# A change to a kernel

A Trainium2 kernel in raw Bass. Each change is traced through the code before it is run; then its result is given, and at the end why.

## The inputs

From the reference program:

~~~python
kernel_name = 'mk_audio_tower_d1_tok_audfeat512_r4_c9ef6a'
~~~

The reference program's inputs, by name, type and shape:

~~~text
x: float32 [32, 375, 128]
L0_tok_weight: float32 [128, 384]
L0_tok_bias: float32 [128]
L0_attn_W_qk: float32 [128, 128]
L0_attn_W_v: float32 [128, 128]
L0_attn_b_v: float32 [128]
L0_ffn_gate_weight: float32 [128, 16]
L0_ffn_w1: float32 [16, 128, 128]
L0_ffn_b1: float32 [16, 128]
L0_ffn_w2: float32 [16, 128, 128]
L0_ffn_b2: float32 [16, 128]
~~~

## The kernel

This version passes the check below. Parts that the changes do not touch are left out, as marked.

~~~python
from contextlib import ExitStack
import concourse.bass as bass
from concourse import mybir
F32 = mybir.dt.float32
BF16 = mybir.dt.bfloat16
I32 = mybir.dt.int32
U32 = mybir.dt.uint32
ALU = mybir.AluOpType
ACT = mybir.ActivationFunctionType
AX_X = mybir.AxisListType.X
# ... lines 11 to 21 stand in the diff
    B, NTOK, D = x.shape
    CTX = w_tok.shape[1] // D
    S = NTOK - CTX + 1
    E = w_gate.shape[1]
    CAP = S // E * 2
    TILES = -(-S // P)
    SP = TILES * P
    LAST = S - (TILES - 1) * P
    LASTX = NTOK - (TILES - 1) * P
    G = P // E
    GROUPS = B // G
    SLOTS = G * CAP
    ROUNDS = -(-CAP // 8)
    LAST_SLOTS = SLOTS - 2 * P
    PAIRS = E // 2
    NF = GROUPS * PAIRS
# ... lines 38 to 40 left out
    GELU_C = 0.044715
    GELU_S = 0.7978845608028654
    RSQRT_MAGIC = 1597463007.0 + 0.5 * (2.0 ** 31 - 2.0 ** 23)
    assert TILES == 3 and D == P and G * E == P and SLOTS <= 3 * P and G == PAIRS
    XCOLS = (TILES - 1) * P + P + CTX - 1
    ROWS = [P, P, LAST_SLOTS]
    SW = [P * (t + 1) for t in range(TILES)]
    SO = [0, P, 3 * P]
    out_rows = out.rearrange("b s d -> (b s) d")
    x_rows = x.rearrange("b s d -> (b s) d")
    with ExitStack() as ctx:
        def sb(name, shape, dt=F32):
            return ctx.enter_context(nc.sbuf_tensor(name, shape, dt))
        def sem(name):
            return ctx.enter_context(nc.semaphore(name))
        ident = sb("ident", [P, P])
        dist_bias = sb("dist_bias", [P, TILES, SP])
        w_tok_raw = sb("w_tok_raw", [P, CTX * D])
        w_v_raw = sb("w_v_raw", [P, D])
        b1_raw = sb("b1_raw", [E, D])
        w_tokT = sb("w_tokT", [P, CTX * D])
        w_vT = sb("w_vT", [P, D])
        b1T = sb("b1T", [P, E])
        w_qk_sb = sb("w_qk_sb", [P, D])
        w_gate_sb = sb("w_gate_sb", [P, E])
        bias_raw = sb("bias_raw", [96, (2 + E) * D])
        bias_parts = sb("bias_parts", [96, 2, (2 + E) * D], BF16)
        bias_rows = sb("bias_rows", [96, (2 + E) * D], BF16)
# ... lines 69 to 74 left out
        xn = sb("xn", [P, TILES, D])
        hres = sb("hres", [P, TILES, D])
        xnT = sb("xnT", [P, SP])
        qT = sb("qT", [P, SP])
        v = sb("v", [P, TILES, D])
        probs = sb("probs", [P, 6 * P])
        row_max = sb("row_max", [P, TILES])
        neg_max = sb("neg_max", [P, TILES])
        row_sum = sb("row_sum", [P, TILES])
# ... lines 84 to 92 left out
        xn2T = sb("xn2T", [P, SP])
        r_max = sb("r_max", [P, TILES, 1])
        r_exp = sb("r_exp", [P, TILES, E])
        r_sum = sb("r_sum", [P, TILES, 1])
        aff = sb("aff", [P, TILES, E, G])
        affT = sb("affT", [P, S])
        top_val = sb("top_val", [P, 8 * ROUNDS])
        top_idx = sb("top_idx", [P, 8 * ROUNDS], U32)
        slots = sb("slots", [P, 2, CAP])
        slot_rows = sb("slot_rows", [2 * E, SLOTS])
        tab_idx = sb("tab_idx", [P, TILES, E], I32)
        tab_gate = sb("tab_gate", [P, TILES, E])
        gather_idx = sb("gather_idx", [P, 2, TILES], I32)
        scatter_idx = sb("scatter_idx", [P, TILES, 2], I32)
        gate = sb("gate", [P, TILES, 2])
        half_b1 = sb("half_b1", [P, 2])
        w1_sb = [sb(f"w1_{i}", [P, D]) for i in "ab"]
# ... lines 110 to 128 stand in the diff
        vec_setup = sem("vec_setup")
        weights_transposed = sem("weights_transposed")
        weights_ready = sem("weights_ready")
        x_loaded = sem("x_loaded")
        x_transposed = sem("x_transposed")
        xT_copied = sem("xT_copied")
        conv_done = sem("conv_done")
        relu_done = sem("relu_done")
        x_vec = sem("x_vec")
        x_stats = sem("x_stats")
        h_kept = sem("h_kept")
# ... lines 140 to 145 left out
        b2_ready = sem("b2_ready")
        vec_split = sem("vec_split")
        pool_split = sem("pool_split")
        xn_ready = sem("xn_ready")
        xn_transposed = sem("xn_transposed")
        xnT_copied = sem("xnT_copied")
        q_done = sem("q_done")
        q_copied = sem("q_copied")
        v_done = sem("v_done")
        s_done = sem("s_done")
        max_ready = sem("max_ready")
        exp_done = sem("exp_done")
# ... lines 158 to 162 left out
        rows_stored = sem("rows_stored")
# ... lines 164 to 171 left out
        t_vec = sem("t_vec")
        slots_ready = sem("slots_ready")
        slots_stored = sem("slots_stored")
        slots_loaded = sem("slots_loaded")
        tab_transposed = sem("tab_transposed")
        tab_ready = sem("tab_ready")
        gather_idx_ready = [sem(f"gather_idx_ready_{i}") for i in "ab"]
        pair_ready = sem("pair_ready")
        table_ready = sem("table_ready")
        gathered = [sem(f"gathered_{i}") for i in "ab"]
        scattered = [sem(f"scattered_{i}") for i in "ab"]
        w1_loaded = [sem(f"w1_loaded_{i}") for i in "ab"]
        w2_loaded = [sem(f"w2_loaded_{i}") for i in "ab"]
        xg_transposed = sem("xg_transposed")
        xgT_copied = sem("xgT_copied")
        ffn1_done = sem("ffn1_done")
        u_copied = sem("u_copied")
        u_squared = sem("u_squared")
        gelu_in_ready = sem("gelu_in_ready")
        tanh_done = sem("tanh_done")
        hid_ready = sem("hid_ready")
        ffn2_done = sem("ffn2_done")
        y_ready = sem("y_ready")
# ... lines 195 to 201 stand in the diff
                    x=j if lo < B else None,
                    a=j - 1 if 1 <= lo <= B else None,
                    c=j - 2 if 2 <= lo <= B + 1 else None,
                    r=j - 3 if 3 <= lo <= B + 2 else None,
# ... lines 206 to 220 stand in the diff
                    with eng.Fori(lo, hi) as j:
                        one(j, lo)
        def split_bias(eng, cols, done, ready):
            raw, rows = bias_raw[:, cols], bias_rows[:, cols]
            p1, p2 = (bias_parts[:, k, cols] for k in range(2))
            eng.tensor_copy(p1, raw).then_inc(done, 1)
            eng.wait_ge(done, 1)
            eng.tensor_copy(rows[0:1, :], p1[0:1, :]).then_inc(done, 1)
            eng.wait_ge(done, 2)
            eng.tensor_tensor(raw, raw, p1, ALU.subtract).then_inc(done, 1)
            eng.wait_ge(done, 3)
# ... lines 232 to 241 left out
        def _(sp):
# ... lines 243 to 247 left out
            def store_rows(b, in_group, g):
                for dst, r, src in ((out_rows, b * S, h2), (xn2_rows[g], in_group * S, xn2)):
                    sp.dma_start(dst[bass.ds(r, 2 * P), :].rearrange("(t p) d -> p t d", p=P), src[:, 0:2, :]) \
                        .then_inc(rows_stored, 16)
                    sp.dma_start(dst[bass.ds(r + 2 * P, LAST), :], src[0:LAST, 2, :]).then_inc(rows_stored, 16)
            def step(at):
                def load(weights, buf, loaded, half, used):
                    if at.f is not None:
                        sp.wait_ge(used, at.f * 2 + half + 1)
                    sp.dma_start(buf[half][:, :], weights[bass.ds(at.next_expert + half, 1)]
                                 .rearrange("a d n -> (a d) n")).then_inc(loaded[half], 16)
                if at.r is not None:
                    sp.wait_ge(xn2_ready, at.r + 1)
                    if not first(at.r):
                        sp.wait_ge(rows_stored, at.r * 64)
                    store_rows(at.r, at.r_in_group, at.r_group)
                if at.x is not None and not (isinstance(at.x, int) and at.x == B - 1):
                    sp.wait_ge(x_transposed, at.x + 1)
                    load_x(at.x + 1)
                if at.prepares:
                    load(w1, w1_sb, w1_loaded, 0, ffn1_done)
                    load(w1, w1_sb, w1_loaded, 1, ffn1_done)
                    load(w2, w2_sb, w2_loaded, 0, ffn2_done)
                    load(w2, w2_sb, w2_loaded, 1, ffn2_done)
                if at.t is not None:
# ... lines 273 to 275 left out
                    sp.dma_start(slot_rows[:, :], slots_dram.rearrange("w (e g) s -> (w e) (g s)", g=G)) \
                        .then_inc(slots_loaded, 16)
            load_x(0)
            for dst, src in ((w_tok_raw[:, :], w_tok), (w_v_raw[:, :], w_v), (b1_raw[:, :], b1),
                             (w_qk_sb[:, :], w_qk), (w_gate_sb[:, :], w_gate)):
# ... lines 281 to 290 left out
        def _(pool):
            pool.memset(ident[:, :], 0.0).then_inc(pool_setup, 1)
            pool.iota(slot_base_i[:, :], pattern=[[0, 1]], base=0, channel_multiplier=1).then_inc(pool_setup, 1)
            pool.wait_ge(pool_setup, 2)
            pool.affine_select(out=ident[:, :], in_=ident[:, :], compare_op=ALU.not_equal, fill=1.0, base=0,
                               pattern=[[-1, P]], channel_multiplier=1).then_inc(pool_setup, 1)
            pool.iota(dist_bias[:, :, :], pattern=[[-P, TILES], [1, SP]], base=0, channel_multiplier=-1,
                      allow_small_or_imprecise_dtypes=True).then_inc(pool_setup, 1)
            pool.wait_ge(pool_setup, 4)
            pool.tensor_scalar(dist_bias[:, :, :], dist_bias[:, :, :], SLOPE, None, ALU.mult).then_inc(pool_setup, 1)
            pool.wait_ge(pool_setup, 5)
            pool.affine_select(out=dist_bias[:, :, :], in_=dist_bias[:, :, :], compare_op=ALU.is_ge, fill=NEG, base=0,
                               pattern=[[P, TILES], [-1, SP]], channel_multiplier=1).then_inc(pool_setup, 1)
            pool.wait_ge(pool_setup, 6)
            pool.wait_ge(bias_loaded, 16 * 9)
            split_bias(pool, slice(2 * D, (2 + E) * D), pool_split, b2_ready)
            pool.wait_ge(b2_ready, 1)
            def gather(f, half, g):
                pool.wait_ge(gather_idx_ready[half], f + 1)
                if not first(f):
                    pool.wait_ge(xg_transposed, f * 2 - 1 + half)
                alone(pool)
                for tt in range(TILES):
                    n = ROWS[tt]
                    pool.indirect_dma_start(
                        out=xg[half][0:n, tt, :], out_offset=None, in_=xn2_rows[g],
                        in_offset=bass.IndirectOffsetOnAxis(ap=gather_idx[0:n, half, tt:tt + 1], axis=0)) \
                        .then_inc(gathered[half], 16)
            def scatter(f, half):
                pool.wait_ge(y_ready, f * 2 + half + 1)
                pool.wait_ge(table_ready, f + 1)
                if half:
                    pool.wait_ge(scattered[0], f * 48 + 48)
                elif not first(f):
                    pool.wait_ge(scattered[1], f * 48)
                alone(pool)
                for tt in range(TILES):
                    n = ROWS[tt]
                    pool.indirect_dma_start(
                        out=out_rows,
                        out_offset=bass.IndirectOffsetOnAxis(ap=scatter_idx[0:n, tt, half:half + 1], axis=0),
# ... lines 332 to 350 stand in the diff
        @block.tensor
        def _(pe):
            mm, tr = nc.tensor.matmul, nc.tensor.transpose
            pe.wait_ge(pool_setup, 6)
            pe.wait_ge(consts_loaded, 16 * 5)
            pe.wait_ge(vec_setup, 5)
            for c in range(CTX):
                tr(ps[5][:, c * P:(c + 1) * P], w_tok_raw[:, c * P:(c + 1) * P], ident[:, :])
            tr(ps[6][:, 0:P], w_v_raw[:, :], ident[:, :])
            tr(ps[6][:, P:P + E], b1_raw[:, :], ident[0:E, 0:E]).then_inc(weights_transposed, 1)
            pe.wait_ge(weights_ready, 1)
            def bias(out_ap, col, start):
                return mm(out_ap, ones_bf[:, 0:out_ap.shape[0]], bias_rows[:, col], start=start, stop=False)
            def step(at):
# ... lines 365 to 382 stand in the diff
                    if not (first(f) and half == 0):
                        pe.wait_ge(y_ready, f * 2 + half)
                    for tt in range(TILES):
# ... lines 386 to 397 stand in the diff
                            last = tr(bank[:, off + k * P:off + (k + 1) * P],
                                      probs[:, SO[tt] + k * P:SO[tt] + (k + 1) * P], ident[:, :])
                        if tt > 0:
                            last.then_inc(pT_done, 1)
                if x is not None:
                    pe.wait_ge(x_loaded, x * 32 + 32)
                    if not first(x):
                        pe.wait_ge(relu_done, x)
                    for tt in range(TILES):
                        n = P if tt < TILES - 1 else LASTX
# ... lines 408 to 421 stand in the diff
                    for tt in range(TILES):
                        for k in range(tt + 1):
# ... lines 424 to 434 stand in the diff
                        pe.wait_ge(bias_ready, 1)
                    for tt in range(TILES):
                        tile = ps_x[:, tt * P:(tt + 1) * P]
                        bias(tile, slice(0, D), True)
                        for k in range(CTX):
# ... lines 440 to 445 stand in the diff
                        pe.wait_ge(pT_copied, c * 2 + 2)
                    for tt in range(TILES):
                        bank, off = (ps_s[0], SO[tt]) if tt < 2 else (ps_s[1], 0)
                        last = mm(bank[:, off:off + SW[tt]], qT[:, tt * P:(tt + 1) * P], xnT[:, 0:SW[tt]],
                                  start=True, stop=True)
# ... lines 451 to 457 stand in the diff
                        pe.wait_ge(attn_added, c + 1)
# ... lines 459 to 466 stand in the diff
                        last = mm(ps_v[:, SP + tt * E:SP + (tt + 1) * E], xn2T[:, tt * P:(tt + 1) * P],
                                  w_gate_sb[:, :], start=True, stop=True)
                    last.then_inc(logits_done, 1)
                if t is not None:
                    pe.wait_ge(aff_ready, G * (t + 1))
                    if a is not None:
                        pe.wait_ge(max_ready, a + 1)
                    for tt in range(TILES):
                        n = P if tt < TILES - 1 else LAST
# ... lines 476 to 485 stand in the diff
                    elif c is not None:
                        pe.wait_ge(attn_added, c + 1)
                    for tt in range(TILES):
                        tile = ps_v[:, tt * P:(tt + 1) * P]
# ... lines 490 to 506 stand in the diff
            A = nc.scalar.activation
            act.wait_ge(weights_transposed, 1)
            A(w_tokT[:, :], ps[5][:, 0:CTX * D], ACT.Copy)
            A(w_vT[:, :], ps[6][:, 0:P], ACT.Copy)
            A(b1T[:, :], ps[6][:, P:P + E], ACT.Copy).then_inc(weights_ready, 1)
            def step(at):
# ... lines 513 to 531 stand in the diff
                    if not first(f):
                        act.wait_ge(scattered[half], f * 48)
                    for tt in range(TILES):
                        n = ROWS[tt]
# ... lines 536 to 590 stand in the diff
            V = nc.vector
            V.memset(bias_raw[:, :], 0.0).then_inc(vec_setup, 1)
            V.memset(bias_rows[:, :].bitcast(F32), 0.0).then_inc(vec_setup, 1)
            V.memset(xT[:, NTOK:XCOLS], 0.0).then_inc(vec_setup, 1)
            V.memset(ones_bf[:, :], 1.0).then_inc(vec_setup, 1)
            V.memset(ps_y[:, :], 0.0).then_inc(vec_setup, 1)
            V.memset(mv[:, :, :], 1.0).then_inc(vec_setup, 1)
            dve.wait_ge(pool_setup, 6)
            V.tensor_scalar(slot_base_i[:, :], slot_base_i[:, :], G - 1, None, ALU.bitwise_and).then_inc(vec_setup, 1)
            dve.wait_ge(vec_setup, 7)
            V.tensor_scalar(slot_base[:, :], slot_base_i[:, :], float(S), None, ALU.mult).then_inc(vec_setup, 1)
# ... lines 602 to 605 left out
            def chain(sem_, base):
                count = [0]
                def add(ins):
                    count[0] += 1
                    ins.then_inc(sem_, 1)
                def link(ins, single=False):
                    add(ins)
# ... lines 613 to 615 left out
                return link, add
            def row_stats(link, src, side):
                for tt in range(TILES):
                    last = V.bn_stats(stats[:, side, tt, :], src[:, tt, :])
                link(last, single=True)
                for tt in range(TILES):
                    last = V.bn_aggr(mv[:, side * TILES + tt, :], stats[:, side, tt, :])
                return last
            def step(at):
                x, a, c, r, t, f = at.x, at.a, at.c, at.r, at.t, at.f
                def next_indices(half):
                    if f is not None:
                        dve.wait_ge(gathered[half], f * 48 + 48)
# ... lines 629 to 634 stand in the diff
                        dve.wait_ge(y_ready, f * 2)
                        alone(dve)
                    V.tensor_copy(gate[:, :, :], tab_gate[:, :, bass.ds(at.expert, 2)])
                    V.tensor_scalar(scatter_idx[:, :, :], tab_idx[:, :, bass.ds(at.expert, 2)],
# ... lines 639 to 651 stand in the diff
                        dve.wait_ge(rsqrt_vec, at.j * 9 + i)
                    if i == 0:
                        ins = V.tensor_scalar(nv[:, :], mv[:, :, 1], EPS, -0.5, ALU.add, ALU.mult)
                    elif i == 1:
                        ins = V.tensor_scalar(rstd[:, :].bitcast(U32), nv[:, :].bitcast(U32), -0.5, RSQRT_MAGIC,
                                              ALU.mult, ALU.add)
                    elif i in (2, 6):
                        ins = V.tensor_tensor(sq[:, :], rstd[:, :], rstd[:, :], ALU.mult)
                    elif i in (3, 7):
                        ins = V.scalar_tensor_tensor(sq[:, :], sq[:, :], 1.0 if i == 3 else 3.375, nv[:, :],
                                                     ALU.mult, ALU.mult)
                    elif i == 4:
                        ins = V.scalar_tensor_tensor(sq[:, :], sq[:, :], 5.0 / 3.0, sq[:, :], ALU.add, ALU.mult)
                    else:
                        ins = V.scalar_tensor_tensor(rstd[:, :], sq[:, :], 1.25 if i == 5 else 2.25, rstd[:, :],
                                                     ALU.add, ALU.mult)
                    ins.then_inc(rsqrt_vec, 1)
                def normalise(src, dst, side):
                    for tt in range(TILES):
                        k = side * TILES + tt
                        last = V.tensor_scalar(dst[:, tt, :], src[:, tt, :], mv[:, k, 0:1], rstd[:, k:k + 1],
                                               ALU.subtract, ALU.mult)
                    return last
                norms = x is not None or c is not None
                clink, cadd = chain(c_vec, None if c is None else c * 3)
                rlink, radd = chain(r_vec, None if r is None else r * 3)
                alink, aadd = chain(a_vec, a)
                xlink, xadd = chain(x_vec, x)
# ... lines 680 to 687 stand in the diff
                    dve.wait_ge(pv_done, c + 1)
                    if not first(c):
                        dve.wait_ge(rows_stored, c * 64)
                    for tt in range(TILES):
                        last = V.scalar_tensor_tensor(h2[:, tt, :], ps_v[:, tt * P:(tt + 1) * P],
                                                      row_inv[:, tt:tt + 1], hres[:, tt, :], ALU.mult, ALU.add)
                    last.then_inc(attn_added, 1)
                    dve.wait_ge(attn_added, c + 1)
                    alone(dve)
                if a is not None:
                    V.tensor_copy(hres[:, :, :], h[:, :, :]).then_inc(h_kept, 1)
# ... lines 699 to 713 stand in the diff
                        dve.wait_ge(s_done, a * 2 + 1 + (tt == 2))
                        alone(dve)
                        last = V.tensor_tensor_reduce(
                            out=probs[:, SO[tt]:SO[tt] + SW[tt]], in0=bank[:, off:off + SW[tt]],
                            in1=dist_bias[:, tt, 0:SW[tt]], scale=1.0, scalar=NEG, op0=ALU.add, op1=ALU.max,
                            accum_out=row_max[:, tt:tt + 1])
                    alink(last)
                    V.tensor_scalar(neg_max[:, :], row_max[:, :], -1.0, None, ALU.mult).then_inc(max_ready, 1)
                if norms:
                    if x is not None:
# ... lines 724 to 728 left out
                    rsqrt(2)
                if r is not None:
                    logits = ps_v[:, SP:SP + TILES * E].rearrange("p (a e) -> p a e", a=TILES)
                    dve.wait_ge(logits_done, r + 1)
                    radd(V.tensor_reduce(r_max[:, :, 0], logits, AX_X, ALU.max))
                if norms:
                    rsqrt(3)
                if r is not None:
                    dve.wait_ge(r_vec, r * 3 + 1)
                    V.tensor_tensor(r_exp[:, :, :], logits, r_max[:, :, :].to_broadcast([P, TILES, E]),
# ... lines 739 to 752 stand in the diff
                    radd(V.tensor_reduce(r_sum[:, :, 0], r_exp[:, :, :], AX_X, ALU.add))
                if norms:
                    rsqrt(8)
                if r is not None:
                    dve.wait_ge(r_vec, r * 3 + 2)
                    rlink(V.reciprocal(r_sum[:, :, :], r_sum[:, :, :]))
                    V.tensor_tensor(aff[:, :, :, bass.ds(at.r_in_group, 1)].rearrange("p a e g -> p a (e g)"),
                                    r_exp[:, :, :], r_sum[:, :, :].to_broadcast([P, TILES, E]), ALU.mult) \
                        .then_inc(aff_ready, 1)
                if norms:
                    dve.wait_ge(rsqrt_vec, at.j * 9 + 9)
                if x is not None:
# ... lines 765 to 772 stand in the diff
                    normalise(h2, xn2, 1).then_inc(xn2_ready, 1)
                if t is not None:
                    tlink, tadd = chain(t_vec, t * 18)
                    dve.wait_ge(aff_transposed, t + 1)
                    tlink(V.tensor_copy(affT[:, :], ps_s[1][:, 0:S]))
                    for k in range(ROUNDS):
                        top = top_val[:, 8 * k:8 * k + 8]
                        tlink(V.max(top, affT[:, :]))
                        place = V.max_index(top_idx[:, 8 * k:8 * k + 8], top, affT[:, :])
                        if k < ROUNDS - 1:
                            tadd(place)
                            tlink(V.match_replace(affT[:, :], top, affT[:, :], -1.0))
                        else:
                            tlink(place)
                    if t > 0:
# ... lines 788 to 800 stand in the diff
def kernel(**inputs):
    import numpy as _np
    import concourse.bacc as _bacc
    from concourse import mybir as _mybir
    from concourse.bass_utils import run_bass_kernel_spmd as _run
    nc = _bacc.Bacc("TRN2", target_bir_lowering=False, num_devices=1)
    arrays, args = {}, []
    for name in _INS:
        a = _np.ascontiguousarray(inputs[name])
        arrays[f"in_{name}"] = a
# ... lines 811 to 822 left out
~~~

## The check

Each version is built for the chip and then run in the instruction-level simulator with its race detector on. The run must end, and the outputs must be finite and agree with the reference within bounds. A version can fail by a data race, a semaphore race, a deadlock, NaN or inf, wrong values, a read of memory that it has not written, or a refusal by the build. The simulator fills memory that was never written with NaN and refuses most reads of bytes that still belong to an earlier tile. The race detector takes semaphore waits and drains, with what follows from them, as order. Queue order serves between TensorE's matmuls and transposes, except in the row-tile case below; on another engine it does not order a compute instruction's write after an earlier compute instruction's read, whatever the distance. It also counts as data races, when nothing orders them, two engines on one PSUM bank and 32-partition quadrant, reads included; two matmuls from different row tiles of one tiling mode into one bank and quadrant; and two Pool instructions in which different Q7 cores both read or both write the same 16 partitions, the cores being counted from each operand's start partition. A wait on an engine's compute instruction covers its earlier compute instructions. Most reads of SBUF or PSUM bytes last written under another tensor's name are refused, padding included.

## Change 1, to the kernel above

~~~diff
--- before.py
+++ after.py
@@ -11,11 +11,12 @@
 P = 128
 NEG = -3.0e38
 class Step:
-    def __init__(self, j, x, a, c, r, r_in_group, r_group, t, f, f_group, expert, next_expert, prepares, after_t):
-        self.after_t = after_t
-        self.j, self.x, self.a, self.c, self.r, self.t, self.f = j, x, a, c, r, t, f
+    def __init__(self, j, x, a, c, r, r_in_group, r_group, t, tables, f, f_group, expert, next_expert, next_group,
+                 prepares):
+        self.j, self.x, self.a, self.c, self.r, self.f = j, x, a, c, r, f
+        self.t, self.tables = t, tables
         self.r_in_group, self.r_group, self.f_group = r_in_group, r_group, f_group
-        self.expert, self.next_expert, self.prepares = expert, next_expert, prepares
+        self.expert, self.next_expert, self.next_group, self.prepares = expert, next_expert, next_group, prepares
 def first(i):
     return isinstance(i, int) and i == 0
 def audio_tower_block(nc, x, w_tok, b_tok, w_qk, w_v, b_v, w_gate, w1, b1, w2, b2, out, xn2_rows, slots_dram):
@@ -110,19 +111,18 @@
         w2_sb = [sb(f"w2_{i}", [P, D]) for i in "ab"]
         xg = [sb(f"xg_{i}", [P, TILES, D]) for i in "ab"]
         y = [sb(f"y_{i}", [P, TILES, D]) for i in "ab"]
-        xgT = sb("xgT", [P, SLOTS])
-        u = sb("u", [P, SLOTS])
-        u_sq = sb("u_sq", [P, SLOTS])
-        gelu_in = sb("gelu_in", [P, SLOTS])
-        tanh_out = sb("tanh_out", [P, SLOTS])
-        hidT = sb("hidT", [P, SLOTS])
+        xgT = [sb(f"xgT_{i}", [P, SLOTS]) for i in "ab"]
+        u = [sb(f"u_{i}", [P, SLOTS]) for i in "ab"]
+        u_sq = [sb(f"u_sq_{i}", [P, SLOTS]) for i in "ab"]
+        gelu_in = [sb(f"gelu_in_{i}", [P, SLOTS]) for i in "ab"]
+        tanh_out = [sb(f"tanh_out_{i}", [P, SLOTS]) for i in "ab"]
+        hidT = [sb(f"hidT_{i}", [P, SLOTS]) for i in "ab"]
         ps = [ctx.enter_context(nc.psum_tensor(f"bank{i}", [P, 512], F32)) for i in range(8)]
         ps_x = ps[1]
         ps_q = ps[0]
         ps_v = ps[2]
         ps_s = [ps[3], ps[4]]
-        ps_g = ps[5]
-        ps_u = ps[6]
+        ps_f = [ps[5], ps[6]]
         ps_y = ps[7]
         consts_loaded = sem("consts_loaded")
         pool_setup = sem("pool_setup")
@@ -195,7 +195,7 @@
         spacer = [sem("spacer_pool"), sem("spacer_vec")]
         block = ctx.enter_context(nc.Block())
         def steps(eng, step):
-            last = B + 2 + PAIRS
+            last = B + 3 + PAIRS
             def one(j, lo):
                 step(Step(
                     j=j,
@@ -206,15 +206,16 @@
                     r_in_group=(lo - 3) % G + (j - lo),
                     r_group=(lo - 3) // G,
                     t=(lo - 10) // G if 10 <= lo <= B + 2 and (lo - 10) % G == 0 else None,
-                    f=j - 11 if lo >= 11 else None,
-                    f_group=(lo - 11) // PAIRS,
-                    expert=2 * ((lo - 11) % PAIRS + (j - lo)),
-                    next_expert=2 * ((lo - 10) % PAIRS + (j - lo)),
-                    prepares=10 <= lo < last,
-                    after_t=(lo - 11) // G if 11 <= lo <= B + 1 and (lo - 11) % G == 0 else None))
-            for lo, hi in ((0, 1), (1, 2), (2, 3), (3, 10), (10, 11), (11, 12), (12, 18), (18, 19), (19, 20), (20, 26),
-                           (26, 27), (27, 28), (28, 31), (31, 32), (32, 33), (33, 34), (34, 35), (35, last),
-                           (last, last + 1)):
+                    tables=(lo - 11) // G if 11 <= lo <= B + 3 and (lo - 11) % G == 0 else None,
+                    f=j - 12 if lo >= 12 else None,
+                    f_group=(lo - 12) // PAIRS,
+                    expert=2 * ((lo - 12) % PAIRS + (j - lo)),
+                    next_expert=2 * ((lo - 11) % PAIRS + (j - lo)),
+                    next_group=(lo - 11) // PAIRS,
+                    prepares=11 <= lo < last))
+            for lo, hi in ((0, 1), (1, 2), (2, 3), (3, 10), (10, 11), (11, 12), (12, 13), (13, 18), (18, 19),
+                           (19, 20), (20, 26), (26, 27), (27, 28), (28, 31), (31, 32), (32, 33), (33, 34),
+                           (34, 35), (35, 36), (36, last), (last, last + 1)):
                 if hi - lo == 1:
                     one(lo, lo)
                 else:
@@ -332,19 +333,14 @@
                         in_=y[half][0:n, tt, :], in_offset=None, compute_op=ALU.add) \
                         .then_inc(scattered[half], 16)
             def step(at):
-                if at.t is not None:
-                    if at.f is not None:
-                        scatter(at.f, 0)
-                        scatter(at.f, 1)
-                    pool.wait_ge(rows_stored, 64 * G * (at.t + 1))
+                if at.tables is not None:
+                    pool.wait_ge(rows_stored, 64 * G * (at.tables + 1))
+                if at.prepares:
                     for half in range(2):
-                        gather(0 if at.f is None else at.f + 1, half, at.t)
-                elif at.f is not None:
-                    if at.prepares:
-                        gather(at.f + 1, 0, at.f_group)
-                        gather(at.f + 1, 1, at.f_group)
-                    scatter(at.f, 0)
-                    scatter(at.f, 1)
+                        gather(0 if at.f is None else at.f + 1, half, at.next_group)
+                if at.f is not None:
+                    for half in range(2):
+                        scatter(at.f, half)
             steps(pool, step)
             pool.wait_ge(scattered[0], NF * 48)
             pool.wait_ge(scattered[1], NF * 48)
@@ -365,18 +361,16 @@
                 x, a, c, r, t, f = at.x, at.a, at.c, at.r, at.t, at.f
                 def gather_transpose(half):
                     pe.wait_ge(gathered[half], f * 48 + 48)
-                    if not (first(f) and half == 0):
-                        pe.wait_ge(xgT_copied, f * 2 + half)
+                    if not first(f):
+                        pe.wait_ge(u_copied, f * 2 + half - 1)
                     for tt in range(TILES):
                         n = ROWS[tt]
-                        last = tr(ps_g[:, tt * P:tt * P + n], xg[half][0:n, tt, :], ident[0:n, 0:n])
+                        last = tr(ps_f[half][:, tt * P:tt * P + n], xg[half][0:n, tt, :], ident[0:n, 0:n])
                     last.then_inc(xg_transposed, 1)
                 def ffn1(half):
                     pe.wait_ge(xgT_copied, f * 2 + half + 1)
                     pe.wait_ge(w1_loaded[half], f * 16 + 16)
-                    if not (first(f) and half == 0):
-                        pe.wait_ge(u_copied, f * 2 + half)
-                    mm(ps_u[:, 0:SLOTS], w1_sb[half][:, :], xgT[:, :], start=True, stop=True).then_inc(ffn1_done, 1)
+                    mm(ps_f[half][:, 0:SLOTS], w1_sb[half][:, :], xgT[half][:, :], start=True, stop=True).then_inc(ffn1_done, 1)
                 def ffn2(half):
                     pe.wait_ge(hid_ready, f * 2 + half + 1)
                     pe.wait_ge(w2_loaded[half], f * 16 + 16)
@@ -386,12 +380,23 @@
                         n = ROWS[tt]
                         tile = ps_y[0:n, tt * P:(tt + 1) * P]
                         bias(tile, bass.ds((at.expert + half + 2) * D, D), True)
-                        last = mm(tile, hidT[:, tt * P:tt * P + n], w2_sb[half][:, :], start=False, stop=True)
+                        last = mm(tile, hidT[half][:, tt * P:tt * P + n], w2_sb[half][:, :], start=False, stop=True)
                     last.then_inc(ffn2_done, 1)
+                if f is not None:
+                    gather_transpose(0)
+                if f is not None:
+                    gather_transpose(1)
+                if a is not None:
+                    pe.wait_ge(xn_ready, a + 1)
+                    if not first(a):
+                        pe.wait_ge(q_copied, a)
+                    for tt in range(TILES):
+                        last = tr(ps_q[:, tt * P:(tt + 1) * P], xn[:, tt, :], ident[:, :])
+                    last.then_inc(xn_transposed, 1)
                 if c is not None:
                     pe.wait_ge(exp_done, c * 3 + 3)
-                    if at.after_t is not None:
-                        pe.wait_ge(t_vec, 18 * at.after_t + 1)
+                    if at.tables is not None:
+                        pe.wait_ge(t_vec, 18 * at.tables + 1)
                     for tt in range(TILES):
                         bank, off = (ps_s[0], SO[tt]) if tt < 2 else (ps_s[1], 0)
                         for k in range(tt + 1):
@@ -408,14 +413,12 @@
                         last = tr(ps_x[:, tt * P:tt * P + n], xs[0:n, tt, :], ident[0:n, 0:n])
                     last.then_inc(x_transposed, 1)
                 if f is not None:
-                    gather_transpose(0)
-                if a is not None:
-                    pe.wait_ge(xn_ready, a + 1)
-                    if not first(a):
-                        pe.wait_ge(q_copied, a)
-                    for tt in range(TILES):
-                        last = tr(ps_q[:, tt * P:(tt + 1) * P], xn[:, tt, :], ident[:, :])
-                    last.then_inc(xn_transposed, 1)
+                    ffn1(0)
+                if a is not None:
+                    pe.wait_ge(xnT_copied, a + 1)
+                    mm(ps_q[:, 0:SP], w_qk_sb[:, :], xnT[:, :], start=True, stop=True).then_inc(q_done, 1)
+                if f is not None:
+                    ffn1(1)
                 if c is not None:
                     pe.wait_ge(v_copied, c + 1)
                     pe.wait_ge(pT_copied, c * 2 + 2)
@@ -424,11 +427,15 @@
                             last = mm(ps_v[:, tt * P:(tt + 1) * P], probsT[:, SO[tt] // P + k, :], v[:, k, :],
                                       start=(k == 0), stop=(k == tt))
                     last.then_inc(pv_done, 1)
-                if f is not None:
-                    ffn1(0)
-                if a is not None:
-                    pe.wait_ge(xnT_copied, a + 1)
-                    mm(ps_q[:, 0:SP], w_qk_sb[:, :], xnT[:, :], start=True, stop=True).then_inc(q_done, 1)
+                if at.tables is not None:
+                    pe.wait_ge(slots_loaded, 16 * (at.tables + 1))
+                    if f is not None and not first(f):
+                        pe.wait_ge(y_ready, f * 2)
+                    for tt in range(TILES):
+                        n = ROWS[tt]
+                        last = tr(ps_y[0:n, tt * 2 * E:(tt + 1) * 2 * E], slot_rows[:, tt * P:tt * P + n],
+                                  ident[0:2 * E, 0:2 * E])
+                    last.then_inc(tab_transposed, 1)
                 if x is not None:
                     pe.wait_ge(xT_copied, x + 1)
                     if first(x):
@@ -440,6 +447,12 @@
                             last = mm(tile, xT[:, tt * P + k:tt * P + k + P], w_tokT[:, k * D:(k + 1) * D],
                                       start=False, stop=(k == CTX - 1))
                     last.then_inc(conv_done, 1)
+                if f is not None:
+                    if at.tables is not None:
+                        pe.wait_ge(tab_ready, at.tables + 1)
+                    if first(f):
+                        pe.wait_ge(b2_ready, 1)
+                    ffn2(0)
                 if a is not None:
                     pe.wait_ge(q_copied, a + 1)
                     if c is not None:
@@ -451,7 +464,7 @@
                         if tt > 0:
                             last.then_inc(s_done, 1)
                 if f is not None:
-                    gather_transpose(1)
+                    ffn2(1)
                 if r is not None:
                     pe.wait_ge(xn2_ready, r + 1)
                     if c is not None:
@@ -459,8 +472,6 @@
                     for tt in range(TILES):
                         last = tr(ps_v[:, tt * P:(tt + 1) * P], xn2[:, tt, :], ident[:, :])
                     last.then_inc(xn2_transposed, 1)
-                if f is not None:
-                    ffn1(1)
                 if r is not None:
                     pe.wait_ge(xn2T_copied, r + 1)
                     for tt in range(TILES):
@@ -476,10 +487,6 @@
                         last = tr(ps_s[1][:, tt * P:tt * P + n], aff[0:n, tt, :, :].rearrange("p e g -> p (e g)"),
                                   ident[0:n, 0:n])
                     last.then_inc(aff_transposed, 1)
-                if f is not None:
-                    if first(f):
-                        pe.wait_ge(b2_ready, 1)
-                    ffn2(0)
                 if a is not None:
                     if r is not None:
                         pe.wait_ge(logits_read, r + 1)
@@ -490,17 +497,6 @@
                         bias(tile, slice(D, 2 * D), True)
                         last = mm(tile, xnT[:, tt * P:(tt + 1) * P], w_vT[:, :], start=False, stop=True)
                     last.then_inc(v_done, 1)
-                if f is not None:
-                    ffn2(1)
-                if t is not None:
-                    pe.wait_ge(slots_loaded, 16 * (t + 1))
-                    if f is not None:
-                        pe.wait_ge(y_ready, f * 2 + 2)
-                    for tt in range(TILES):
-                        n = ROWS[tt]
-                        last = tr(ps_y[0:n, tt * 2 * E:(tt + 1) * 2 * E], slot_rows[:, tt * P:tt * P + n],
-                                  ident[0:2 * E, 0:2 * E])
-                    last.then_inc(tab_transposed, 1)
             steps(pe, step)
         @block.scalar
         def _(act):
@@ -513,19 +509,20 @@
                 x, a, c, r, f = at.x, at.a, at.c, at.r, at.f
                 def copy_gathered(half):
                     act.wait_ge(xg_transposed, f * 2 + half + 1)
-                    A(xgT[:, :], ps_g[:, 0:SLOTS], ACT.Copy, scale=0.5).then_inc(xgT_copied, 1)
-                def bias_and_square(half):
+                    A(xgT[half][:, :], ps_f[half][:, 0:SLOTS], ACT.Copy, scale=0.5).then_inc(xgT_copied, 1)
+                def bias(half):
                     act.wait_ge(ffn1_done, f * 2 + half + 1)
-                    if half == 0:
-                        act.wait_ge(pair_ready, f + 1)
-                    if not (first(f) and half == 0):
-                        act.wait_ge(hid_ready, f * 2 + half)
-                    A(u[:, :], ps_u[:, 0:SLOTS], ACT.Identity, bias=half_b1[:, half:half + 1]).then_inc(u_copied, 1)
+                    act.wait_ge(pair_ready, f + 1)
+                    if not first(f):
+                        act.wait_ge(hid_ready, f * 2 + half - 1)
+                    A(u[half][:, :], ps_f[half][:, 0:SLOTS], ACT.Identity, bias=half_b1[:, half:half + 1]) \
+                        .then_inc(u_copied, 1)
+                def square(half):
                     act.wait_ge(u_copied, f * 2 + half + 1)
-                    A(u_sq[:, :], u[:, :], ACT.Square, scale=2.0 * GELU_C ** 0.5).then_inc(u_squared, 1)
+                    A(u_sq[half][:, :], u[half][:, :], ACT.Square, scale=2.0 * GELU_C ** 0.5).then_inc(u_squared, 1)
                 def tanh(half):
                     act.wait_ge(gelu_in_ready, f * 2 + half + 1)
-                    A(tanh_out[:, :], gelu_in[:, :], ACT.Tanh, scale=2.0 * GELU_S).then_inc(tanh_done, 1)
+                    A(tanh_out[half][:, :], gelu_in[half][:, :], ACT.Tanh, scale=2.0 * GELU_S).then_inc(tanh_done, 1)
                 def weigh(half):
                     act.wait_ge(ffn2_done, f * 2 + half + 1)
                     act.wait_ge(table_ready, f + 1)
@@ -536,55 +533,60 @@
                         last = A(y[half][0:n, tt, :], ps_y[0:n, tt * P:(tt + 1) * P], ACT.Copy,
                                  scale=gate[0:n, tt, half:half + 1])
                     last.then_inc(y_ready, 1)
+                if f is not None:
+                    copy_gathered(0)
+                if f is not None:
+                    copy_gathered(1)
+                if a is not None:
+                    act.wait_ge(xn_transposed, a + 1)
+                    A(xnT[:, :], ps_q[:, 0:SP], ACT.Copy).then_inc(xnT_copied, 1)
                 if c is not None:
                     for i in range(2):
                         act.wait_ge(pT_done, c * 2 + i + 1)
                         A(probsT[:, 3 * i:3 * i + 3, :].rearrange("p a b -> p (a b)"), ps_s[i][:, 0:SP],
                           ACT.Copy).then_inc(pT_copied, 1)
+                if f is not None:
+                    bias(0)
+                if f is not None:
+                    square(0)
                 if x is not None:
                     act.wait_ge(x_transposed, x + 1)
                     A(xT[:, 0:NTOK], ps_x[:, 0:NTOK], ACT.Copy).then_inc(xT_copied, 1)
                 if f is not None:
-                    copy_gathered(0)
-                if a is not None:
-                    act.wait_ge(xn_transposed, a + 1)
-                    A(xnT[:, :], ps_q[:, 0:SP], ACT.Copy).then_inc(xnT_copied, 1)
-                if f is not None:
-                    bias_and_square(0)
+                    bias(1)
+                if f is not None:
+                    square(1)
                 if a is not None:
                     act.wait_ge(q_done, a + 1)
                     A(qT[:, :], ps_q[:, 0:SP], ACT.Copy, scale=SCALE).then_inc(q_copied, 1)
                 if f is not None:
                     tanh(0)
+                if f is not None:
+                    tanh(1)
                 if x is not None:
                     act.wait_ge(conv_done, x + 1)
                     if a is not None:
                         act.wait_ge(h_kept, a + 1)
                     A(h[:, :, :].rearrange("p a b -> p (a b)"), ps_x[:, 0:SP], ACT.Relu).then_inc(relu_done, 1)
                 if f is not None:
-                    copy_gathered(1)
+                    weigh(0)
+                if a is not None:
+                    act.wait_ge(max_ready, a + 1)
+                    for tt in range(TILES):
+                        tile = probs[:, SO[tt]:SO[tt] + SW[tt]]
+                        A(tile, tile, ACT.Exp, bias=neg_max[:, tt:tt + 1],
+                          accum_out=row_sum[:, tt:tt + 1]).then_inc(exp_done, 1)
+                if f is not None:
+                    weigh(1)
                 if r is not None:
                     act.wait_ge(xn2_transposed, r + 1)
                     A(xn2T[:, :], ps_v[:, 0:SP], ACT.Copy).then_inc(xn2T_copied, 1)
-                if a is not None:
-                    act.wait_ge(max_ready, a + 1)
-                    for tt in range(TILES):
-                        tile = probs[:, SO[tt]:SO[tt] + SW[tt]]
-                        A(tile, tile, ACT.Exp, bias=neg_max[:, tt:tt + 1],
-                          accum_out=row_sum[:, tt:tt + 1]).then_inc(exp_done, 1)
-                if f is not None:
-                    bias_and_square(1)
                 if r is not None:
                     act.wait_ge(logits_read, r + 1)
                     A(r_exp[:, :, :], r_exp[:, :, :], ACT.Exp).then_inc(r_exp_done, 1)
-                if f is not None:
-                    tanh(1)
-                    weigh(0)
                 if a is not None:
                     act.wait_ge(v_done, a + 1)
                     A(v[:, :, :].rearrange("p a b -> p (a b)"), ps_v[:, 0:SP], ACT.Copy).then_inc(v_copied, 1)
-                if f is not None:
-                    weigh(1)
             steps(act, step)
         @block.vector
         def _(dve):
@@ -629,6 +631,14 @@
                         alone(dve)
                     V.tensor_copy(gather_idx[:, half, :], tab_idx[:, :, bass.ds(at.next_expert + half, 1)]
                                   .rearrange("p a e -> p (a e)")).then_inc(gather_idx_ready[half], 1)
+                def make_tables(g):
+                    if f is not None:
+                        dve.wait_ge(table_ready, f + 1)
+                    dve.wait_ge(tab_transposed, g + 1)
+                    tab = ps_y[:, 0:TILES * 2 * E].rearrange("p (a w e) -> p a w e", a=TILES, w=2)
+                    V.tensor_copy(tab_idx[:, :, :], tab[:, :, 0, :])
+                    V.tensor_copy(tab_gate[:, :, :], tab[:, :, 1, :]).then_inc(tab_ready, 1)
+                    dve.wait_ge(tab_ready, g + 1)
                 def scatter_table():
                     if not first(f):
                         dve.wait_ge(scattered[1], f * 48)
@@ -639,13 +649,13 @@
                                     float(at.f_group * G * S), None, ALU.add).then_inc(table_ready, 1)
                 def gelu_argument(half):
                     dve.wait_ge(u_squared, f * 2 + half + 1)
-                    V.scalar_tensor_tensor(gelu_in[:, :], u_sq[:, :], 1.0, u[:, :], ALU.add, ALU.mult) \
+                    V.scalar_tensor_tensor(gelu_in[half][:, :], u_sq[half][:, :], 1.0, u[half][:, :], ALU.add, ALU.mult) \
                         .then_inc(gelu_in_ready, 1)
                 def hidden(half):
                     dve.wait_ge(tanh_done, f * 2 + half + 1)
-                    if not (first(f) and half == 0):
-                        dve.wait_ge(ffn2_done, f * 2 + half)
-                    V.scalar_tensor_tensor(hidT[:, :], tanh_out[:, :], 1.0, u[:, :], ALU.add, ALU.mult) \
+                    if not first(f):
+                        dve.wait_ge(ffn2_done, f * 2 + half - 1)
+                    V.scalar_tensor_tensor(hidT[half][:, :], tanh_out[half][:, :], 1.0, u[half][:, :], ALU.add, ALU.mult) \
                         .then_inc(hid_ready, 1)
                 def rsqrt(i):
                     if i:
@@ -680,8 +690,8 @@
                 if f is not None:
                     V.tensor_scalar(half_b1[:, :], b1T[:, bass.ds(at.expert, 2)], 0.5, None, ALU.mult) \
                         .then_inc(pair_ready, 1)
-                    if at.prepares and t is None:
-                        next_indices(0)
+                if f is not None:
+                    gelu_argument(0)
                 if c is not None:
                     dve.wait_ge(exp_done, c * 3 + 3)
                     clink(V.reciprocal(row_inv[:, :], row_sum[:, :]))
@@ -699,15 +709,22 @@
                 if c is not None:
                     cadd(row_stats(clink, h2, 1))
                 if f is not None:
-                    gelu_argument(0)
-                    if at.prepares and t is None:
-                        next_indices(1)
+                    scatter_table()
+                if at.tables is not None:
+                    make_tables(at.tables)
+                if at.prepares:
+                    next_indices(0)
+                    next_indices(1)
+                if f is not None:
+                    hidden(0)
+                if f is not None:
+                    gelu_argument(1)
+                if f is not None:
+                    hidden(1)
                 if x is not None:
                     dve.wait_ge(relu_done, x + 1)
                     alone(dve)
                     row_stats(xlink, h, 0).then_inc(x_stats, 1)
-                if f is not None:
-                    hidden(0)
                 if a is not None:
                     for tt in range(TILES):
                         bank, off = (ps_s[0], SO[tt]) if tt < 2 else (ps_s[1], 0)
@@ -739,14 +756,8 @@
                                     ALU.subtract).then_inc(logits_read, 1)
                 if norms:
                     rsqrt(4)
-                if f is not None:
-                    gelu_argument(1)
-                if norms:
                     rsqrt(5)
                     rsqrt(6)
-                if f is not None:
-                    scatter_table()
-                if norms:
                     rsqrt(7)
                 if r is not None:
                     dve.wait_ge(r_exp_done, r + 1)
@@ -765,8 +776,6 @@
                     if not first(x):
                         dve.wait_ge(xn_transposed, x)
                     normalise(h, xn, 0).then_inc(xn_ready, 1)
-                if f is not None:
-                    hidden(1)
                 if c is not None:
                     if not first(c):
                         dve.wait_ge(xn2_transposed, c)
@@ -788,13 +797,6 @@
                         dve.wait_ge(slots_stored, 16 * t)
                     V.tensor_scalar(slots[:, 0, :], top_idx[:, 0:CAP], slot_base[:, 0:1], None, ALU.add)
                     V.tensor_copy(slots[:, 1, :], top_val[:, 0:CAP]).then_inc(slots_ready, 1)
-                    dve.wait_ge(tab_transposed, t + 1)
-                    tab = ps_y[:, 0:TILES * 2 * E].rearrange("p (a w e) -> p a w e", a=TILES, w=2)
-                    V.tensor_copy(tab_idx[:, :, :], tab[:, :, 0, :])
-                    V.tensor_copy(tab_gate[:, :, :], tab[:, :, 1, :]).then_inc(tab_ready, 1)
-                    dve.wait_ge(tab_ready, t + 1)
-                    next_indices(0)
-                    next_indices(1)
             steps(dve, step)
 _INS = ["x", "L0_tok_weight", "L0_tok_bias", "L0_attn_W_qk", "L0_attn_W_v", "L0_attn_b_v", "L0_ffn_gate_weight",
         "L0_ffn_w1", "L0_ffn_b1", "L0_ffn_w2", "L0_ffn_b2"]
~~~

### Trace

1. Hunks in order.
- Step: `after_t` goes; `tables` and `next_group` come.
- SBUF: `xgT,u,u_sq,gelu_in,tanh_out,hidT` become pairs; `ps_g,ps_u` (banks 5, 6) become `ps_f[half]`.
- steps: `last = B+3+PAIRS`, `f=j-12`, `tables` at lo 11, 19, 27, 35, `prepares=11<=lo<last`.
- Pool: gathers for f+1 before the scatters of f.
- PE, ACT, DVE: FFN pieces moved; table transposes and `make_tables` one step after t; waits on `u_copied`, `hid_ready`, `ffn2_done` go two back.

2. Constants. t at lo=10, 18, 26, 34 with `10<=lo<=B+2` gives B=32, G=8, GROUPS=4, E=16, PAIRS=8, NF=32. last=43, f=0..31 on j=12..43. Ranges: (12,13), (13,18), (18,19), (19,20), (20,26), (26,27), (27,28), (28,31), (31,32), ..., (35,36), (36,43), (43,44). next_group at lo=20: 9//8=1; (13,18): 0; 18: 7//8=0; 19: 1; 28: 2; 36: 3. f_group at 20: 1; at 19: 7//8=0. In (13,18), expert runs 2*(1..5); at (36,43), next_expert = 2*(25%8=1 .. 7), closing at f=31. x is j for lo<32, a for 1..32, c for 2..33, r for 3..34. (28,31) does not cross B. Indices close.

3. Space: SLOTS = 8*CAP, between 257 and 384, so six added tiles are at most 6*1536 = 9216 bytes per partition. The total cannot be formed from the printed lines; growth is small.

4. Does the step-11 table path run in order? At j=10, DVE does max rounds and `slots_ready`; SP stores and loads `slot_rows`. At j=11, PE waits `slots_loaded` 16*(g+1), transposes into ps_y, increments `tab_transposed`; DVE `make_tables` waits it, reads ps_y, increments `tab_ready`. f is None there. SP's t body is partly left out, but its load remains under `at.t`. Overwriting `slot_rows` at j=18 comes after the j=11 transposes; the load depends on `slots_ready`, produced by DVE after `tab_transposed` was waited at j=11. Closed.

5. ps_y at j=19 (f=7). PE waits `y_ready >= 14`: f=6's weighs are done. Transposes go into ps_y, then DVE reads; PE waits `tab_ready` before `ffn2(0)`, so the bank passes cleanly. DVE `make_tables` waits `table_ready >= f+1 = 8`, made just before by `scatter_table`, whose own reads of `tab_idx,tab_gate` precede: the wait orders write after read. `next_indices` reads before that table rewrite were at j=18, writing `gather_idx`. Those copies increment `gather_idx_ready`, but are earlier on DVE than the `table_ready` instruction; a wait on it covers earlier ones. Closed.

6. At j=11, `next_indices` with f None: its wait is skipped. At j=12, f=0, `gathered[half] >= 48` before rewriting `gather_idx`: gather 0 was issued by Pool at j=11. gather at j=12 is index 1: waits `gather_idx_ready >= 2`, `xg_transposed >= 1*2-1+half` = 1, 2. PE at j=12 produces 1 and 2 first. Closed. In gather, `f` inside a Fori is a runtime value and `first` false; `first(0)` applies at j=11. Pool's `rows_stored` 64*8*1=512 at j=11 covers r=0..7, stored at j=3..10. Closed.

7. Pool scatter order. scatter(f,0) waits `y_ready f*2+1`, and the gathers for f+1 sit ahead on Pool. They need `gather_idx_ready f+2`, from DVE after `scatter_table`. `scatter_table` waits `scattered[1] >= f*48` (f-1's scatter) and `y_ready >= f*2`. No dependence on this step's scatter. ACT `weigh` waits `scattered[half] f*48`, previous also. No cycle.

8. PE/ACT/DVE cycle hunt at a full step (j=13, f=1). PE: gt0, gt1 (`u_copied >= 1, 2`), xn transpose (a: `xn_ready a+1`; DVE's `normalise(h)` of the previous step's x, as a=j-1). pT transposes, x transposes (`relu_done x` from the previous step). ffn1(0) waits `xgT_copied 3`: ACT has done copy_gathered 0, 1. q matmul waits `xnT_copied`. ffn1(1). PV waits `v_copied`, `pT_copied`. conv. ffn2(0) waits `hid_ready 3`. DVE order: gelu_argument(0) needs `u_squared 3`: ACT square(0) needs ffn1(0) and `pair_ready`. ACT order ahead: xgT copies, xnT, pT copies, bias(0). All fed by PE up to ffn1(0). Then DVE h2 needs `pv_done`: PE needs ffn1(1), whose wait is `xgT_copied 4`, done.
DVE then `scatter_table`, `make_tables` (PE table transpose follows PV, before conv), `next_indices`: `gathered >= f*48+48`, issued earlier. `hidden(0)` needs tanh(0): ACT bias(1), square(1), q copy, tanh(0) with `gelu_in_ready 3` given. ACT tanh(1), however, waits `gelu_in_ready 4`, from DVE gelu_argument(1) after hidden(0): fed. Then conv relu on ACT, DVE `row_stats` on `relu_done`. PE ffn2(0) after conv needs hidden(0). Next scores need `q_copied`. `hres` copy's `h_kept` precedes. No cycle so far.

9. Later half. ACT weigh(0) needs `ffn2_done 3` and `table_ready`. ACT Exp after weigh(0) needs `max_ready`: DVE needs `s_done`; PE scores follow ffn2(0), needing `q_copied`, `pT_copied`. PE ffn2(1) needs `hid_ready` 4 and `y_ready f*2+1` = weigh(0). weigh(1) after Exp: fed. PE xn2 transposes wait `xn2_ready r+1`, previous step. ACT xn2T, logits, r_exp; DVE's `rsqrt(4)` and on. `max_ready a+1` before the aff transposes into bank 4. Closed. At j=12 on f first and tables None it is the same.

10. Bank 4 at step 11: DVE copied `affT` from ps_s[1] at j=10; PE waits `t_vec 18*tables+1`, the first link. `t_vec` per t is 18: one for affT plus three per full round; unchanged. Does step 11's PE `at.tables` wait sit under `c is not None`? At j=35, c is None (c up to 33), so no bank 4 write follows; closed.

11. Double buffer hazards. ps_f[half]: gather transpose (PE) → copy (ACT) → ffn1, waiting `xgT_copied f*2+half+1` → bias (ACT) → next transpose waits `u_copied f*2+half-1`. For f=1, half=0 that is 1 = bias of f=0 half 0; increments are in order f0h0, f0h1. Good. xgT[half] rewrite by ACT at f+1: reader ffn1(f,half), ordered because ACT waited `ffn1_done` in bias. u[half]: bias waits `hid_ready f*2+half-1`; f=1, half=0: 1; half=1: 2. Good. u_sq: reader gelu_argument precedes hidden on DVE, covered by the same wait. gelu_in rewritten by DVE: reader tanh(f-1), DVE waited `tanh_done` in hidden. tanh_out rewritten by ACT tanh(f): reader hidden(f-1), covered by `hid_ready`. hidT: `ffn2_done f*2+half-1`; f=1, half=0: 1. Good.

12. half_b1 at j=13: `V.tensor_scalar(half_b1...)` reads nothing new, but writes over what ACT bias(f-1, 1) reads. What orders it? DVE waited `u_squared` 2 in gelu_argument(1) of f-1, after bias(1) on ACT. Closed. gate: `y_ready f*2` before rewriting. scatter_idx: `scattered[1]`, and scatter(1) waits `scattered[0]`, so both are done.

13. `slot_rows`/`w1` loads: SP `prepares` from j=11 loads f=0 without a wait, next_expert 0; at j=12 `ffn1_done >= 1`, 2, then `ffn2_done`. SP at j=13 needs the x load and `rows_stored` ahead: xn2_ready of r at this step comes late but needs only `c` work; SP then loads x, then w1 for f+1. `load` blocks on `ffn2_done f*2+2` at the end of its step; the next step's x load follows. PE x transpose at j+1 uses the x loaded in step j before `prepares`. Closed. At j=18 slots store follows the weight loads; `make_tables` is a step later.

14. xn2_rows at group boundary: SP stores r=8.. into group 1 rows, `xn2_rows[g]`, separate per group. scatter into out_rows for group 0 starts at j=12 after `rows_stored 512`. Group 3: tables at 35 waits 64*32=2048, r=31 stored at j=34. Closed. The `rows_stored` wait with later stores: per-step SP waits `rows_stored r*64` before issuing the next, so an increment from a later store cannot fill the count.

15. PV and bank 2 order: xn2 transposes wait `attn_added`; the v matmul waits `logits_read`; ACT Copy of v at the end. The removed ACT Exp placement: weigh between does not alter `exp_done`. ACT reads ps_y in weigh while DVE reads ps_y only in make_tables, which PE orders by `tab_ready` then ffn2. PE's table transposes cover rows 0:n only; the tail rows of ps_y, partitions LAST_SLOTS up for tt=2, hold memset or earlier FFN data: written. Converting that to I32 is unused past n.

16. Forecast weighing: no fault found. The riskiest new access is the table transpose into bank 7 at j=19, 27 between `weigh(1)` of f-1 and `ffn2(0)`; `pe.wait_ge(y_ready, f * 2)` and `pe.wait_ge(tab_ready, ...)` close it. The left-out space total and SP lines leave some doubt. A pass is forecast.

Verdict before the run: it passes the check (chance of passing: 77 in 100).

### Result

The version passed the check.

## Why change 1 passed

A near version failed with a data race:

~~~text
RaceCondition: Single-core race (core 0)
WRITE(tab_idx) without proper synchronization with prior op READ(tab_idx) which is DVE instruction #924, but this WRITE is only synchronized with DVE instructions through #919.
Prior Instruction I-5167 : DVE TensorScalarPtr out=[dt.int32@scatter_idx_set:[[6, 128], [1, 6]]] in=[dt.int32@tab_idx_set+14:[[48, 128], [16, 3], [1, 2]], 0] op0=AluOpType.add reverse0=False op1=AluOpType.bypass reverse1=False apply_transpose=False is_tensor_scalar_addr=False is_scalar_tensor_tensor=False is_tensor_tensor_scan=False negate_second_output=False  update:S[table_ready]++1
[cut]
~~~

From that version to this one:

~~~diff
--- before.py
+++ after.py
@@ -633,4 +633,6 @@
                                   .rearrange("p a e -> p (a e)")).then_inc(gather_idx_ready[half], 1)
                 def make_tables(g):
+                    if f is not None:
+                        dve.wait_ge(table_ready, f + 1)
                     dve.wait_ge(tab_transposed, g + 1)
                     tab = ps_y[:, 0:TILES * 2 * E].rearrange("p (a w e) -> p a w e", a=TILES, w=2)
~~~

The easiest place to break is `make_tables` at j=19, 27 and 35. There f is 7, 15 or 23, and `scatter_table` has only just read `tab_idx` and `tab_gate` on the Vector engine. `make_tables` then overwrites both.

The read is the `V.tensor_scalar(scatter_idx...)` that increments `table_ready`. The rule is the check's own: outside TensorE, queue order does not order a compute instruction's write after an earlier compute instruction's read. The added `dve.wait_ge(table_ready, f + 1)` does order it. At f=7 it waits for 8, the increment of that very read, and it also covers the earlier copy into `gate`.

The near version lacks only those two lines. Its message names a write of `tab_idx` against DVE instruction #924, which reads `tab_idx_set+14` and updates `table_ready`, with ordering only through #919. Offset 14 is expert 14, so f is 7, 15, 23 or 31; `make_tables` follows `scatter_table` only at the first three, and which of them the run stopped at is not printed. `tab_transposed` does not help, because the PE transposes do not wait for `table_ready`.

The doubled FFN buffers hold by waits two halves back, such as `hid_ready` at `f * 2 + half - 1`.

On a chip. No chip run of this version is shown, and a pass in the simulator leaves that open.

The trace in hindsight. The forecast was right. Step 5 decided it: it found the `table_ready` wait at 8 and said that it orders the write after the read. Step 16 nevertheless ranked the bank 7 transpose as riskiest and listed j=19 and 27, leaving out j=35.

Step 13 is false in "xn2_ready of r at this step comes late": at j=13, r is 10 and needs a count of 11, which c=10 gave at j=12. Step 10's breakdown of the 18 `t_vec` increments is short: one for `affT` and three for each of five full rounds give 16, and the last round, which has no `match_replace`, adds the other two.

Steps 4 and 13 leaned on the partly omitted SP lines for the slot store. The result settles the doubts over those lines and over the space total.

To carry over. When a table rewrite is moved to follow a read of the same table on the Vector engine, check for a wait on the increment of that read or of a later compute instruction of that engine, or for an explicit drain, between the two. A wait on another engine's semaphore serves only if that engine's earlier waits, with what follows from them, cover the read.
